# A change to a kernel

A Trainium2 kernel in raw Bass. Each change is traced through the code before it is run; then its result is given, and at the end why.

## The inputs

From the reference program:

~~~python
kernel_name = 'mk_adj_resnorm_d4_adj_r2_5aefa1'
~~~

The reference program's inputs, by name, type and shape:

~~~text
x: float32 [64, 128, 256]
adj: float32 [64, 128, 128]
L0_gnn_W1: float32 [512, 256]
L0_gnn_b1: float32 [512]
L0_gnn_gamma: float32 [512]
L0_gnn_beta: float32 [512]
L0_gnn_W2: float32 [256, 512]
L0_gnn_b2: float32 [256]
L1_gnn_W_qk: float32 [128, 256]
L1_gnn_W_v: float32 [256, 256]
L2_gnn_Wv: float32 [256, 256]
L2_gnn_bv: float32 [256]
L2_gnn_aw: float32 [512, 1]
L2_gnn_ab: float32 [1]
L2_gnn_Wk: float32 [3, 256, 256]
L2_gnn_bk: float32 [3, 256]
L3_gnn_w: float32 [256, 256]
L3_gnn_a: float32 [256]
~~~

## The kernel

This version passes the check below. Parts that the changes do not touch are left out, as marked.

~~~python
import numpy as np
import concourse.bass as bass
from concourse import mybir
from contextlib import ExitStack
F32 = mybir.dt.float32
F16 = mybir.dt.float16
ALU = mybir.AluOpType
ACT = mybir.ActivationFunctionType
AX = mybir.AxisListType
GRAPHS, N, D, H = 64, 128, 256, 512
GP = 4
AFTER = 2
G = GRAPHS // GP
C = GP * N
DT = D // 128
HT = H // 128
# ... lines 17 to 24 left out
def upto(g, per, k):
    return g * per + k
def xcols(g):
    return bass.ds(g * (GP * D), GP * D)
def gcols(g, j):
    return bass.ds(g * (GP * D) + j * D, D)
def acols(g):
    return bass.ds(g * C, C)
def over_groups(eng, step, lead, lag):
    first = 4 if lag else 2
    for g in range(-lead, first):
        step(g, g % 2, lambda k, g=g: 0 <= g + k < G)
    with eng.Fori(first // 2, G // 2 - 1) as pair:
        step(pair * 2, 0, lambda k: True)
        step(pair * 2 + 1, 1, lambda k: True)
    for g in range(G - 2, G + lag):
        step(g, g % 2, lambda k, g=g: 0 <= g + k < G)
def is_first(g):
    return isinstance(g, int) and g == 0
def over_layers(eng, programs, unrolled=False):
    before, drain = None, 0
    for step, lead, lag in programs:
        first = 4 if lag else 2
        for g in range(-2, first):
            if g >= -lead:
                step(g, g % 2, lambda k, g=g: 0 <= g + k < G)
            if 0 <= g + AFTER < drain:
                before(G + g + AFTER, (g + AFTER) % 2, lambda k, g=g: g + AFTER + k < 0)
        if not unrolled:
            with eng.Fori(first // 2, G // 2 - 1) as pair:
                step(pair * 2, 0, lambda k: True)
                step(pair * 2 + 1, 1, lambda k: True)
        for g in range(first if unrolled else G - 2, G):
            step(g, g % 2, lambda k, g=g: 0 <= g + k < G)
        before, drain = step, lag
    for g in range(G, G + drain):
        before(g, g % 2, lambda k, g=g: g + k < G)
def reused(g, back=2):
    return not isinstance(g, int) or g >= back
# ... lines 64 to 66 left out
    return nc.tensor.matmul(out, lhs[0], rhs[0], start=False, stop=stop, **kw)
def build(nc, x, adj, W1, b1, gamma, beta, W2, b2, W_qk, W_v, Wv, bv, aw, ab, Wk, bk, w3, a3, out):
    ctx = ExitStack()
    with ctx:
        def sb(name, shape, dt=F32):
            return ctx.enter_context(nc.sbuf_tensor(name, shape, dt))
        def halves(name, shape):
            return [sb(f"{name}_{s}", shape, F16) for s in ("hi", "lo")]
        K = Parts()
        K.bank = [ctx.enter_context(nc.psum_tensor(f"bank{i}", [128, 512], F32)) for i in range(8)]
        K.x = sb("x_resident", [128, GRAPHS * D])
        K.at = sb("adjT_resident", [128, GRAPHS * N])
        K.asum = sb("adj_row_sums", [128, GRAPHS])
        K.ident = sb("ident", [128, 128])
        K.ident16 = sb("ident16", [128, 128], F16)
        K.ones = sb("ones", [128, 128])
        K.ones16 = sb("ones16", [128, 128], F16)
        K.minus_half = sb("minus_half", [128, GP])
        K.w1 = halves("W1T", [128, DT, H])
        K.w2 = halves("W2T", [128, HT, D + 1])
        K.qkv = halves("qkvT", [128, DT, 2 * QK + D])
        K.wk = halves("Wk", [128, DT, 3 * D + 2])
        K.w3 = halves("w3", [128, DT, D + 1])
        K.b1 = sb("b1_col", [128, HT])
        K.w2beta = sb("W2beta_rows", [128, D])
        K.edge_bias = sb("edge_bias", [128, 1])
        K.b2row = sb("b2_parts", [128, D], F16)
        K.bkrow = sb("bk_parts", [128, D], F16)
        K.xd = x.rearrange("g n d -> n g d")
        K.ad = adj.rearrange("g n e -> n g e")
        K.od = out.rearrange("g n d -> n g d")
# ... lines 98 to 111 stand in the diff
            layers = [layer1(nc, K, ctx, tiles), second]
        layers.append(layer3(nc, K, ctx))
        with nc.Block() as block:
            @block.sync
            def _(sp):
                over_layers(sp, [sync(sp) for sync, _, _, _, _ in layers], unrolled=True)
                sp.wait_ge(K.stored, 16 * (G - 1 + GP))
            @block.tensor
            def _(pe):
                over_layers(pe, [tensor(pe) for _, tensor, _, _, _ in layers])
            @block.scalar
            def _(act):
                over_layers(act, [scalar(act) for _, _, scalar, _, _ in layers])
            @block.vector
            def _(dve):
                over_layers(dve, [vector(dve) for _, _, _, vector, _ in layers])
            @block.gpsimd
            def _(pool):
                over_layers(pool, [gpsimd(pool) for _, _, _, _, gpsimd in layers])
def setup(nc, K, W1, b1, gamma, beta, W2, b2, W_qk, W_v, Wv, bv, aw, ab, Wk, bk, w3, a3):
    ctx = ExitStack()
    with ctx:
        def sb(name, shape, dt=F32):
            return ctx.enter_context(nc.sbuf_tensor(name, shape, dt))
        def sem(name):
            return ctx.enter_context(nc.semaphore(name))
        w1n, w2n = sb("w1n", [128, HT, D]), sb("w2n", [128, DT, H])
        wqn, wvn = sb("wqn", [128, D]), sb("wvn", [128, DT, D])
        gam, bet, gam_s = sb("gam", [128, HT]), sb("bet", [128, HT]), sb("gam_scaled", [128, HT])
        b2n, bkn, bks = sb("b2n", [128, D]), sb("bkn", [128, 3, D]), sb("bk_sums", [128, 3, D])
        l2v, l2k = sb("l2v", [128, DT, D]), sb("l2k", [128, 3, DT, D])
        awb, bvb, abb = sb("awb", [128, 2 * D]), sb("bvb", [128, D]), sb("abb", [128, 1])
        w3n, a3b = sb("w3n", [128, DT, D]), sb("a3b", [128, D])
        w2g, w2b, w2c = sb("w2_gamma", [128, HT, D]), sb("w2_beta", [128, HT, D]), sb("w2_centred", [128, HT, D + 1])
        wkf, w3f = sb("wkf", [128, DT, 3 * D + 2]), sb("w3f", [128, DT, D + 1])
        prod, ssum, edge = sb("prod", [128, 8, D]), sb("ssum", [128, DT, 2]), sb("edge", [128, 4])
# ... lines 148 to 155 left out
        with nc.Block() as block:
# ... lines 157 to 170 left out
            def _(sp):
                sp.dma_start(w2n[:], W2.rearrange("(t p) h -> p t h", p=128)).then_inc(w12_in, 16)
                sp.dma_start(w1n[:], W1.rearrange("(t p) d -> p t d", p=128)).then_inc(w12_in, 16)
                for g in range(2):
                    load_adj(K, sp, g, g)
                for dst, src in rest:
                    sp.dma_start(dst, src).then_inc(rest_in, 16)
                for g in range(2):
                    load_x(K, sp, g, g)
            @block.gpsimd
            def _(pool):
# ... lines 182 to 197 left out
                pool.tensor_tensor(K.w3[1][:], w3f[:], K.w3[0][:], ALU.subtract)
                pool.wait_ge(wk3_hi, 2)
                pool.tensor_tensor(K.wk[1][:], wkf[:], K.wk[0][:], ALU.subtract)
            @block.tensor
            def _(pe):
                pe.wait_ge(const, 4)
                pe.wait_ge(w12_in, 32)
                for h in range(HT):
                    for d in range(DT):
# ... lines 207 to 210 left out
                for d in range(DT):
                    for h in range(HT):
# ... lines 213 to 217 left out
                for h in range(HT):
                    m = pe.matmul(K.bank[6][:, 0:D], K.ones[:], w2g[:, h, :], start=h == 0, stop=h == HT - 1)
                m.then_inc(fold_ps, 1)
                for h in range(HT):
                    m = pe.matmul(K.bank[7][:, 0:D], K.ones[:], w2b[:, h, :], start=h == 0, stop=h == HT - 1)
                m.then_inc(fold_ps, 1)
                pe.wait_ge(rest_in, rest_loaded)
                for d in range(DT):
                    pe.transpose(K.bank[4 + d][:, D:D + 128], wqn[:, d * 128:(d + 1) * 128], K.ident[:])
                    for e in range(DT):
# ... lines 228 to 231 left out
            def _(act):
# ... lines 233 to 239 left out
                for d in range(DT):
                    act.activation(K.w1[0][:, d, :], K.bank[d][:], ACT.Copy, scale=W_SCALE).then_inc(w12_hi, 1)
                act.wait_ge(w2c_ok, HT + 1)
                act.activation(K.w2[0][:], w2c[:], ACT.Copy).then_inc(w12_hi, 1)
                act.wait_ge(const, 9)
                act.activation(bks[:, 2, :], bks[:, 1, :], ACT.Copy, scale=WK_SCALE).then_inc(bk_scaled, 1)
                act.activation(K.b2row[:], b2n[:], ACT.Copy).then_inc(row_hi, 1)
                act.wait_ge(rest_in, rest_loaded)
                act.activation(w3f[:, :, 0:D], w3n[:], ACT.Copy, scale=W3_SCALE).then_inc(wk3_part, 1)
                for c, k in ((0, 2), (D + 2, 1), (2 * D + 2, 0)):
                    act.activation(wkf[:, :, c:c + D], l2k[:, k], ACT.Copy, scale=WK_SCALE).then_inc(wk3_part, 1)
                act.wait_ge(wk3_part, 7)
                act.activation(K.w3[0][:], w3f[:], ACT.Copy).then_inc(wk3_hi, 1)
                act.wait_ge(wT_ps, 3)
                for d in range(DT):
                    act.activation(K.qkv[0][:, d, :], K.bank[4 + d][:, 0:2 * QK + D], ACT.Copy,
                                   scale=W_SCALE).then_inc(qkv_hi, 1)
                act.activation(K.wk[0][:], wkf[:], ACT.Copy).then_inc(wk3_hi, 1)
                act.wait_ge(bk_scaled, 1)
                act.activation(K.bkrow[:], bks[:, 2, :], ACT.Copy).then_inc(row_hi, 1)
            @block.vector
            def _(dve):
# ... lines 262 to 266 left out
                for h in range(HT):
# ... lines 268 to 270 left out
                for h in range(HT):
# ... lines 272 to 274 left out
                dve.wait_ge(w12_hi, DT)
                for d in range(DT):
                    dve.scalar_tensor_tensor(K.w1[1][:, d, :], K.bank[d][:], W_SCALE, K.w1[0][:, d, :],
                                             ALU.mult, ALU.subtract)
# ... lines 279 to 281 left out
                for h in range(HT):
                    dve.tensor_tensor(w2c[:, h, 0:D], w2g[:, h, :], mean[:], ALU.subtract).then_inc(w2c_ok, 1)
                dve.wait_ge(fold_ps, 2)
                dve.tensor_copy(K.w2beta[:], K.bank[7][:, 0:D])
                dve.wait_ge(rest_in, rest_loaded)
                for d in range(DT):
                    dve.tensor_tensor(prod[:, 4 + d, :], w3n[:, d, :], a3b[:], ALU.mult).then_inc(prod_ok, 1)
                for d in range(DT):
                    for s in range(2):
                        dve.tensor_tensor(prod[:, 2 * d + s, :], l2v[:, d, :], awb[:, s * D:(s + 1) * D],
                                          ALU.mult).then_inc(prod_ok, 1)
                for s in range(2):
                    dve.tensor_tensor(prod[:, 6 + s, :], bvb[:], awb[:, s * D:(s + 1) * D],
                                      ALU.mult).then_inc(prod_ok, 1)
                dve.wait_ge(prod_ok, 8)
                for d in range(DT):
                    dve.tensor_reduce(w3f[:, d, D:D + 1], prod[:, 4 + d, :], AX.X, ALU.add).then_inc(wk3_part, 1)
                for d in range(DT):
                    dve.tensor_reduce(ssum[:, d, :], prod[:, 2 * d:2 * d + 2, :], AX.X, ALU.add).then_inc(folding, 1)
                dve.tensor_reduce(edge[:, 0:2], prod[:, 6:8, :], AX.X, ALU.add).then_inc(folding, 1)
                dve.wait_ge(folding, 4)
                dve.tensor_scalar(wkf[:, :, D:D + 2], ssum[:], WK_SCALE, None, ALU.mult).then_inc(wk3_part, 1)
                dve.wait_ge(w12_hi, DT + 1)
                dve.tensor_tensor(K.w2[1][:], w2c[:], K.w2[0][:], ALU.subtract)
                dve.wait_ge(folding, 5)
                dve.tensor_tensor(edge[:, 2:3], edge[:, 0:1], edge[:, 1:2], ALU.add).then_inc(folding, 1)
                dve.wait_ge(folding, 6)
                dve.tensor_tensor(K.edge_bias[:], edge[:, 2:3], abb[:], ALU.add)
                dve.wait_ge(qkv_hi, DT)
                for d in range(DT):
                    dve.scalar_tensor_tensor(K.qkv[1][:, d, :], K.bank[4 + d][:, 0:2 * QK + D], W_SCALE,
                                             K.qkv[0][:, d, :], ALU.mult, ALU.subtract)
                low = slice(32, 33)
                dve.wait_ge(row_hi, 2)
                dve.tensor_tensor(K.b2row[low, :], b2n[low, :], K.b2row[low, :], ALU.subtract)
                dve.tensor_tensor(K.bkrow[low, :], bks[low, 2, :], K.bkrow[low, :], ALU.subtract)
# ... lines 318 to 324 stand in the diff
    ctx = ExitStack()
    with ctx:
        def sb(name, shape, dt=F32):
            return ctx.enter_context(nc.sbuf_tensor(name, shape, dt))
        def sem(name):
            return ctx.enter_context(nc.semaphore(name))
        def halves(name, shape):
            return [sb(f"{name}_{s}", shape, F16) for s in ("hi", "lo")]
        bank = K.bank
        b_adj, b_gram = bank[0], bank[1]
        b_mix, b_hid, b_z = bank[2:4], bank[4:6], bank[6:8]
        adjn = K.adjn
        inc = [sb(f"incT{p}", [128, C], F16) for p in range(2)]
        wcol = halves("wcol", [128, GP])
        cnt, cnt1, rcnt = sb("cnt", [128, GP]), sb("cnt1", [128, GP]), sb("rcnt", [128, GP])
        rcs = halves("rcs", [128, GP])
        incb = [halves(f"incB{p}", [128, C]) for p in range(2)]
        dcl, drc, dpos, dinv = (sb(f"d{i}", [128, GP]) for i in range(4))
# ... lines 343 to 349 stand in the diff
        zf, zn = sb("zf", [128, GP, D + 2]), [sb(f"zn{p}", [128, GP, D]) for p in range(2)]
        zm2, zvar, zrs = sb("zm2", [128, GP]), sb("zvar", [128, GP]), sb("zrs", [128, GP])
        L = norm(nc, ctx, "l0", 2)
        adj_in, x_in, xst, xst_in = K.adj_in, K.x_in, K.xst, K.xst_in
        adjT_ps, adjT_sb, inc_ok, wcol_ok, small, incb_ok = map(
            sem, ("adjT_ps", "adjT_sb", "inc_ok", "wcol_ok", "small", "incb_ok"))
        deg_ps, gram_ps, dinv_ok, dbc_ps, dbc_sb, pf_ok = map(
            sem, ("deg_ps", "gram_ps", "dinv_ok", "dbc_ps", "dbc_sb", "pf_ok"))
        px_ps, px_hi, px_lo = map(sem, ("px_ps", "px_hi", "px_lo"))
        hid_ps, hf_ok, h_hi, h_sq, h_lo, hqs_ok = map(
            sem, ("hid_ps", "hf_ok", "h_hi", "h_sq", "h_lo", "hqs_ok"))
        z_ps, zf_ok, zvar_ok, zrs_ok, zn_ok = map(sem, ("z_ps", "zf_ok", "zvar_ok", "zrs_ok", "zn_ok"))
        y_ps = sem("y_ps")
        dchain = sem("dchain")
        with nc.Block() as block:
            @block.sync
            def _(sp):
                def load(g, p, has):
                    if has(0) and reused(g):
                        sp.wait_ge(adjT_ps, upto(g - 2, 1, 1))
                        load_adj(K, sp, g, p)
# ... lines 371 to 376 stand in the diff
                    pe.wait_ge(adj_in[p], 8 * (g - p) + 16)
                    if reused(g, 1):
                        pe.wait_ge(dbc_sb, upto(g - 1, 1, 1))
                    for j in range(GP):
                        m = pe.transpose(b_adj[:, j * N:(j + 1) * N], adjn[p][:, j, :], K.ident[:])
                    m.then_inc(adjT_ps, 1)
                def hidden(g, p, h):
                    if h == 0:
                        pe.wait_ge(px_lo, upto(g, 2, 2))
                        pe.wait_ge(px_hi, upto(g, 2, 2))
                    if h >= 2 or reused(g, 1):
                        pe.wait_ge(h_hi, upto(g, HT, h - 1))
                        pe.wait_ge(hf_ok, upto(g, HT, h - 1))
                    for d in range(DT):
                        m = triple(nc, b_hid[h % 2][:], [w[:, d, h * 128:(h + 1) * 128] for w in K.w1],
                                   [s[:, d, :] for s in px[p]], start=d == 0, stop=d == DT - 1)
                    m.then_inc(hid_ps, 1)
                def gram(g, p):
                    pe.wait_ge(incb_ok, upto(g, 2, 2))
                    if reused(g, 1):
                        pe.wait_ge(pf_ok, upto(g - 1, 1, 1))
                    for j in range(GP):
                        c = slice(j * N, (j + 1) * N)
                        pe.matmul(b_gram[:, c], inc[p][:, c], incb[p][1][:, c], start=True, stop=False)
                        m = pe.matmul(b_gram[:, c], inc[p][:, c], incb[p][0][:, c], start=False, stop=True)
                    m.then_inc(gram_ps, 1)
                def degree(g, p):
                    pe.wait_ge(wcol_ok, upto(g, 2, 2))
                    pe.wait_ge(inc_ok, upto(g, 1, 1))
                    pe.wait_ge(adjT_sb, upto(g, 1, 1))
                    for j in range(GP):
# ... lines 408 to 418 left out
                def mix_x(g, p, d):
                    if d == 0:
                        pe.wait_ge(xst_in[p], 8 * (g - p) + 16)
# ... lines 422 to 426 left out
                    for j in range(GP):
                        c = slice(j * N, (j + 1) * N)
                        m = pe.matmul(b_mix[d][:, c], xst[p][:, j, d * 128:(d + 1) * 128], pf[p][:, c],
                                      start=True, stop=True)
                    m.then_inc(px_ps, 1)
                def project(g, j):
                    if j >= 2 or reused(g, 1):
                        pe.wait_ge(zf_ok, upto(g, GP, j - 1))
                    for h in range(HT):
                        if j == 0:
                            pe.wait_ge(h_lo, upto(g, HT, h + 1))
                        triple(nc, b_z[j % 2][:, 0:D + 1], [s[:, h, j * N:(j + 1) * N] for s in hs],
                               [w[:, h, :] for w in K.w2], start=h == 0, stop=h == HT - 1)
# ... lines 440 to 444 left out
                def mix_z(g, p, i):
                    if isinstance(g, int) and g == G - 1:
# ... lines 447 to 492 left out
                over_groups(pe, step, 1, 2)
            @block.scalar
            def _(act):
                def hidden(g, h):
                    act.wait_ge(hid_ps, upto(g, HT, h + 1))
                    if reused(g, 1):
                        act.wait_ge(h_lo, upto(g - 1, HT, h + 1))
                        act.wait_ge(h_sq, upto(g - 1, HT, h + 1))
                    act.activation(hf[:, h, :], b_hid[h % 2][:], ACT.Relu, bias=K.b1[:, h:h + 1],
                                   scale=1.0 / W_SCALE).then_inc(hf_ok, 1)
                    if reused(g, 1):
                        act.wait_ge(z_ps, upto(g - 1, GP, GP))
                    act.activation(hs[0][:, h, :], b_hid[h % 2][:], ACT.Relu, bias=K.b1[:, h:h + 1],
                                   scale=1.0 / W_SCALE).then_inc(h_hi, 1)
                def square(g, h):
                    act.wait_ge(hf_ok, upto(g, HT, h + 1))
                    if reused(g, 1):
                        act.wait_ge(hqs_ok, upto(g - 1, 3, 3))
                    act.activation(hq[:, h, :], hf[:, h, :], ACT.Square).then_inc(h_sq, 1)
                def copy_z(g, j):
                    act.wait_ge(z_ps, upto(g, GP, j + 1))
                    if reused(g, 1):
                        act.wait_ge(zn_ok, upto(g - 1, GP, GP))
                    act.activation(zf[:, j, :], b_z[j % 2][:, 0:D + 2], ACT.Copy,
                                   scale=1.0 / W_SCALE).then_inc(zf_ok, 1)
                def copy_degrees(g):
                    act.wait_ge(dbc_ps, upto(g, 1, 1))
                    if reused(g, 1):
                        act.wait_ge(pf_ok, upto(g - 1, 1, 1))
                    act.activation(dbc[:], b_adj[:], ACT.Copy).then_inc(dbc_sb, 1)
                def mixed_high(g, p, d):
                    act.wait_ge(px_ps, upto(g, 2, d + 1))
# ... lines 525 to 535 stand in the diff
                        mixed_high(g, p, 0)
                    if has(-1):
                        copy_z(g - 1, 1)
                    if has(0):
                        mixed_high(g, p, 1)
                    if has(-1):
                        copy_z(g - 1, 2)
                        copy_z(g - 1, 3)
                    if has(0):
                        hidden(g, 0)
                        hidden(g, 1)
                        square(g, 0)
                        hidden(g, 2)
                        square(g, 1)
                        hidden(g, 3)
                        square(g, 2)
                    if has(1):
                        copy_degrees(g + 1)
                    if has(0):
                        square(g, 3)
                    if has(-2):
                        norm_apply(K, L, act, g - 2, p, 0)
                        norm_apply(K, L, act, g - 2, p, 1)
                    if has(2):
                        copy_adj(g + 2)
                    if has(-2):
                        norm_apply(K, L, act, g - 2, p, 2)
                        norm_apply(K, L, act, g - 2, p, 3)
                over_groups(act, step, 2, 2)
            @block.vector
            def _(dve):
                def incidence(g, p):
                    dve.wait_ge(adjT_sb, upto(g, 1, 1))
                    if reused(g):
                        dve.wait_ge(deg_ps, upto(g - 2, 1, 1))
                    dve.tensor_scalar(inc[p][:], K.at[:, acols(g)], 0.0, None, ALU.not_equal).then_inc(inc_ok, 1)
                def edge_weights(g):
                    first = K.at[:, acols(g)].rearrange("p (g n) -> p g n", g=GP)[:, :, 0]
                    if reused(g, 1):
                        dve.wait_ge(deg_ps, upto(g - 1, 1, 1))
                    dve.tensor_scalar(wcol[0][:], first, 1.0, None, ALU.mult).then_inc(wcol_ok, 1)
                    dve.wait_ge(wcol_ok, upto(g, 2, 1))
                    dve.tensor_tensor(wcol[1][:], first, wcol[0][:], ALU.subtract).then_inc(wcol_ok, 1)
                def counts(g, p):
                    dve.wait_ge(inc_ok, upto(g, 1, 1))
                    dve.tensor_reduce(cnt[:], inc[p][:].rearrange("p (g n) -> p g n", g=GP), AX.X,
                                      ALU.add).then_inc(small, 1)
                    dve.wait_ge(small, upto(g, 5, 1))
                    dve.tensor_scalar(cnt1[:], cnt[:], 1.0, 1.0 / CNT_SCALE, ALU.max, ALU.mult).then_inc(small, 1)
                    dve.wait_ge(small, upto(g, 5, 2))
                    dve.reciprocal(rcnt[:], cnt1[:]).then_inc(small, 1)
                    dve.wait_ge(small, upto(g, 5, 3))
                    dve.tensor_copy(rcs[0][:], rcnt[:]).then_inc(small, 1)
                    dve.wait_ge(small, upto(g, 5, 4))
                    dve.tensor_tensor(rcs[1][:], rcnt[:], rcs[0][:], ALU.subtract).then_inc(small, 1)
# ... lines 591 to 597 left out
                def degrees(g):
# ... lines 599 to 611 left out
                    dve.tensor_tensor(dis[1][:], dinv[:], dis[0][:], ALU.subtract).then_inc(dinv_ok, 1)
                def hidden_low(g, h):
                    dve.wait_ge(hf_ok, upto(g, HT, h + 1))
                    dve.wait_ge(h_hi, upto(g, HT, h + 1))
                    if reused(g, 1):
                        dve.wait_ge(z_ps, upto(g - 1, GP, GP))
                    dve.tensor_tensor(hs[1][:, h, :], hf[:, h, :], hs[0][:, h, :],
                                      ALU.subtract).then_inc(h_lo, 1)
# ... lines 620 to 625 left out
                def mixed_low(g, p, d):
                    dve.wait_ge(px_hi, upto(g, 2, d + 1))
                    if reused(g):
                        dve.wait_ge(hid_ps, upto(g - 2, HT, HT))
                    dve.tensor_tensor(px[p][1][:, d, :], b_mix[d][:], px[p][0][:, d, :],
                                      ALU.subtract).then_inc(px_lo, 1)
                def layer_out(g, p, i):
# ... lines 633 to 636 left out
                    dve.scalar_tensor_tensor(L.pre[p][:, 2 * i:2 * i + 2, :].rearrange("p a b -> p (a b)"),
                                             b_mix[i][:], 0.5, K.x[:, bass.ds(g * (GP * D) + i * 2 * D, 2 * D)],
                                             ALU.mult, ALU.add).then_inc(L.pre_ok, 1)
                def hidden_norm(g):
# ... lines 641 to 643 left out
                    dve.scalar_tensor_tensor(zvar[:], zf[:, :, D + 1], W_SCALE / H, zm2[:], ALU.mult,
                                             ALU.subtract).then_inc(zvar_ok, 1)
# ... lines 646 to 670 left out
                    if has(-1):
                        layer_out(g - 1, q, 0)
                        norm_row(L, dve, g - 1, q, 0, 2)
                    if has(1):
                        operator(g + 1, q)
                    if has(-1):
                        layer_out(g - 1, q, 1)
                        norm_row(L, dve, g - 1, q, 1, 2)
                        norm_row(L, dve, g - 1, q, 2, 2)
                        norm_row(L, dve, g - 1, q, 3, 2)
                    if has(2):
                        incidence(g + 2, p)
                        edge_weights(g + 2)
                    if has(-1):
                        norm_variance(L, dve, g - 1, q, 0.25 * EPS)
                    if has(1):
                        mixed_low(g + 1, q, 0)
                        mixed_low(g + 1, q, 1)
                    if has(2):
                        counts(g + 2, p)
                        degrees(g + 2)
                    if has(0):
                        hidden_norm(g)
                    if has(2):
                        scale_incidence(g + 2, p, 0)
                        scale_incidence(g + 2, p, 1)
                over_groups(dve, step, 2, 1)
            @block.gpsimd
            def _(pool):
                def hidden_power(g):
                    pool.wait_ge(zvar_ok, upto(g, 3, 3))
# ... lines 702 to 707 stand in the diff
                        pool.wait_ge(hqs_ok, upto(g, 3, h - 1))
                    elif reused(g, 1):
                        pool.wait_ge(z_ps, upto(g - 1, GP, GP))
                    pool.tensor_tensor((hqs if h == HT - 1 else hqp[:, h - 1, :])[:],
                                       (hq[:, 0, :] if h == 1 else hqp[:, h - 2, :])[:],
# ... lines 713 to 718 stand in the diff
                        hidden_power(g + 1)
                    if has(2):
                        sum_squares(g + 2, 1)
                        sum_squares(g + 2, 2)
                        sum_squares(g + 2, 3)
                over_groups(pool, step, 2, 0)
def norm(nc, ctx, tag, deep=2, tiles=None):
    L = Parts()
    L.deep = deep
    tiles = tiles or ctx
    def sb(name, shape):
        made = [tiles.enter_context(nc.sbuf_tensor(f"{tag}_{name}{i}", shape, F32)) for i in range(deep)]
        return [made[p % deep] for p in range(2)]
    L.pre, L.st = sb("pre", [128, GP, D]), sb("st", [128, GP, 6])
    L.veps, L.rstd, L.nmr = (sb(name, [128, GP]) for name in ("veps", "rstd", "nmr"))
    L.mdiff, L.m2, L.dd, L.msum, L.mneg = (tiles.enter_context(nc.sbuf_tensor(f"{tag}_{name}", [128, GP], F32))
                                           for name in ("mdiff", "m2", "dd", "msum", "mneg"))
    L.pre_ok, L.st_ok, L.agg, L.mean_ok, L.rstd_ok, L.nmr_ok, L.x_new = (
        ctx.enter_context(nc.semaphore(f"{tag}_{name}"))
        for name in ("pre_ok", "st_ok", "agg", "mean_ok", "rstd_ok", "nmr_ok", "x_new"))
    return L
def pre_free(L, dve, g):
    if reused(g, L.deep):
        dve.wait_ge(L.x_new, upto(g - L.deep, GP, GP))
def norm_row(L, dve, g, p, j, per=GP):
    if j % (GP // per) == 0:
        dve.wait_ge(L.pre_ok, upto(g, per, j // (GP // per) + 1))
    if j == 0 and reused(g, L.deep):
        dve.wait_ge(L.mean_ok, upto(g - L.deep, 2, 1))
    dve.bn_stats(L.st[p][:, j, :], L.pre[p][:, j, :]).then_inc(L.st_ok, 1)
def norm_variance(L, dve, g, p, eps):
    dve.wait_ge(L.st_ok, upto(g, GP, GP))
    st = L.st[p]
    dve.tensor_tensor(L.mdiff[:], st[:, :, 1], st[:, :, 4], ALU.subtract).then_inc(L.agg, 1)
    dve.scalar_tensor_tensor(L.m2[:], st[:, :, 2], eps * D, st[:, :, 5], ALU.add, ALU.add).then_inc(L.agg, 1)
    dve.wait_ge(L.agg, upto(g, 4, 1))
    dve.scalar_tensor_tensor(L.dd[:], L.mdiff[:], 0.25, L.mdiff[:], ALU.mult, ALU.mult).then_inc(L.agg, 1)
    dve.wait_ge(L.agg, upto(g, 4, 3))
    if reused(g, L.deep):
        dve.wait_ge(L.rstd_ok, upto(g - L.deep, 1, 1))
    dve.scalar_tensor_tensor(L.veps[p][:], L.m2[:], 1.0 / D, L.dd[:], ALU.mult, ALU.add).then_inc(L.agg, 1)
def norm_scales(K, L, pool, g, p):
    pool.wait_ge(L.st_ok, upto(g, GP, GP))
    pool.tensor_tensor(L.msum[:], L.st[p][:, :, 1], L.st[p][:, :, 4], ALU.add).then_inc(L.mean_ok, 1)
    pool.wait_ge(L.mean_ok, upto(g, 2, 1))
    pool.tensor_tensor(L.mneg[:], L.msum[:], K.minus_half[:], ALU.mult).then_inc(L.mean_ok, 1)
    pool.wait_ge(L.agg, upto(g, 4, 4))
    if reused(g, L.deep):
        pool.wait_ge(L.x_new, upto(g - L.deep, GP, GP))
    pool.tensor_tensor(L.rstd[p][:], L.veps[p][:], K.minus_half[:], ALU.pow).then_inc(L.rstd_ok, 1)
    pool.wait_ge(L.mean_ok, upto(g, 2, 2))
    pool.wait_ge(L.rstd_ok, upto(g, 1, 1))
    pool.tensor_tensor(L.nmr[p][:], L.mneg[:], L.rstd[p][:], ALU.mult).then_inc(L.nmr_ok, 1)
def norm_apply(K, L, act, g, p, j):
    if j == 0:
        act.wait_ge(L.nmr_ok, upto(g, 1, 1))
    act.activation(K.x[:, gcols(g, j)], L.pre[p][:, j, :], ACT.Identity,
                   bias=L.nmr[p][:, j:j + 1], scale=L.rstd[p][:, j:j + 1]).then_inc(L.x_new, 1)
def front(nc, ctx):
# ... lines 778 to 784 stand in the diff
    return F
def front_of(shared, layer):
# ... lines 787 to 793 stand in the diff
    return not isinstance(g, int) or F.made <= g < G + F.ahead
def x_group(K, g):
    return K.x[:, xcols(g - G if isinstance(g, int) and g >= G else g)].rearrange("p (g d) -> p g d", g=GP)
def x_high(K, F, L, act, g, p):
    if isinstance(g, int) and g >= G:
# ... lines 799 to 810 stand in the diff
    for s in range(2):
        sp.wait_ge((F.x_hi, F.x_lo)[s], upto(F.base + g, 1, 1))
# ... lines 813 to 819 stand in the diff
    def sem(name):
        return ctx.enter_context(nc.semaphore(f"l1_{name}"))
    bank = K.bank
    b_xT, b_qkv, b_ak, b_sm = bank[0:2], bank[2:6], bank[6], bank[7]
    L = norm(nc, ctx, "l1", tiles=tiles)
    vqk = [sb(f"vqk{p}", [128, GP, D + 2 * QK + 1]) for p in range(2)]
    ast = [sb(f"adjT{p}", [128, C]) for p in range(2)]
    qa, w = sb("qa", [128, GP, QK]), sb("w", [128, GP])
    wmax, wneg, wexp, wsum = sb("wmax", [GP, 1]), sb("wneg", [GP, 1]), sb("wexp", [GP, N]), sb("wsum", [GP, 1])
    wsc, wrec, wn, wgt = sb("wsc", [GP, 1]), sb("wrec", [GP, 1]), sb("wn", [GP, N]), sb("wgt", [128, GP])
    qkv_ps, qkv_sb, k_one, ak_ps = map(sem, ("qkv_ps", "qkv_sb", "k_one", "ak_ps"))
    a_in = [sem(f"a_in{p}") for p in range(2)]
    qa_ok, w_ok, asum_ok, wT_ps, wmax_ok, wneg_ok, wexp_ok, wrec_ok, wn_ok, wB_ps, wgt_ok = map(
        sem, ("qa_ok", "w_ok", "asum_ok", "wT_ps", "wmax_ok", "wneg_ok", "wexp_ok", "wrec_ok", "wn_ok",
              "wB_ps", "wgt_ok"))
    SC = 1.0 / (W_SCALE * W_SCALE * QK ** 0.5)
    F = front_of(K.F, 1)
    K.qkv_sb, K.asum_ok, K.qa_ok, K.wgt_ok = qkv_sb, asum_ok, qa_ok, wgt_ok
    K.x_new[1], K.scores_after[2] = L.x_new, [(qkv_sb, G * GP)]
    def sync(sp):
        def stage_adj(g, p):
            if reused(g):
                sp.wait_ge(ak_ps, upto(g - 2, 1, 1))
            sp.dma_start(ast[p][:], K.at[:, acols(g)]).then_inc(a_in[p], 16)
        def step(g, p, has):
            if halves_due(F, g + 2):
                transpose_x(F, sp, g + 2, p, (qkv_ps, GP))
            if has(2):
                stage_adj(g + 2, p)
            if is_first(g):
                for first in range(2):
                    load_adj(K, sp, first, first)
        return step, 2, 0
    def tensor(pe):
        def project(g, p, j):
# ... lines 855 to 858 left out
            for d in range(DT):
                m = triple(nc, b_qkv[j][:, 0:2 * QK + D], [s[:, j, d, :] for s in F.xT[p]],
                           [w[:, d, :] for w in K.qkv], start=d == 0, stop=d == DT - 1)
            m.then_inc(qkv_ps, 1)
        def aggregate(g, p):
            pe.wait_ge(a_in[p], 8 * (g - p) + 16)
            pe.wait_ge(qkv_sb, upto(g, GP, GP))
            if isinstance(g, int) and g == 0:
# ... lines 867 to 898 left out
    def scalar(act):
        def copy_qkv(g, p, j):
# ... lines 901 to 904 left out
            act.activation(vqk[p][:, j, 0:D + 2 * QK], b_qkv[j][:, 0:2 * QK + D], ACT.Copy).then_inc(qkv_sb, 1)
# ... lines 906 to 928 left out
    def vector(dve):
# ... lines 930 to 940 left out
        def scores(g, p):
# ... lines 942 to 946 left out
            dve.tensor_scalar(K.asum[:, bass.ds(g * GP, GP)], ak[:, :, QK], 1.0, None,
# ... lines 948 to 1000 left out
def attention_front(nc, K, ctx, layer, width):
    S = Parts()
    S.s_ps, S.s_hi, S.s_lo, S.s_bias, S.sj_ps, S.t_ok, S.e_ok, S.u_ok = (
        ctx.enter_context(nc.semaphore(f"l{layer}_{name}"))
        for name in ("s_ps", "s_hi", "s_lo", "s_bias", "sj_ps", "t_ok", "e_ok", "u_ok"))
    S.s = [ctx.enter_context(nc.sbuf_tensor(f"l{layer}_s_{s}", [128, GP], F16)) for s in ("hi", "lo")]
    S.bias = ctx.enter_context(nc.sbuf_tensor(f"l{layer}_bias", [128, GP], F32))
    S.t = ctx.enter_context(nc.sbuf_tensor(f"l{layer}_t", [128, C], F32))
    S.lr = ctx.enter_context(nc.sbuf_tensor(f"l{layer}_lr", [128, C], F32))
    S.e = ctx.enter_context(nc.sbuf_tensor(f"l{layer}_e", [128, C], F32))
    S.u = ctx.enter_context(nc.sbuf_tensor(f"l{layer}_u", [128, C], F32))
    S.width, S.layer = width, layer
    return S
def node_scores(nc, K, F, S, pe, g, p, b, weights, column):
    if is_first(g):
        for done, count in K.scores_after[S.layer]:
# ... lines 1017 to 1021 left out
    for j in range(GP):
        for d in range(DT):
            m = triple(nc, b[:, j * S.width:(j + 1) * S.width], [s[:, j, d, :] for s in F.xT[p]],
                       [w[:, d, column:column + S.width] for w in weights], start=d == 0, stop=d == DT - 1)
    m.then_inc(S.s_ps, 1)
def split_scores(S, dve, g, b):
# ... lines 1028 to 1033 left out
    dve.tensor_tensor(S.s[1][:], sj, S.s[0][:], ALU.subtract).then_inc(S.s_lo, 1)
# ... lines 1035 to 1043 left out
def layer2(nc, K, ctx):
    def sb(name, shape, dt=F32):
        return ctx.enter_context(nc.sbuf_tensor(f"l2_{name}", shape, dt))
    def sem(name):
        return ctx.enter_context(nc.semaphore(f"l2_{name}"))
    bank = K.bank
    b_xT, b_far, b_near, b_s, b_t = bank[0:2], bank[4], bank[5:8], bank[2], bank[3]
    L, S = norm(nc, ctx, "l2"), attention_front(nc, K, ctx, 2, 2)
    adjn, adj_in = K.adjn, K.adj_in
    before_l2 = 8 * G
    rsum, reps, rinv = sb("rsum", [128, GP]), sb("reps", [128, GP]), sb("rinv", [128, GP])
    tf = sb("tf", [128, C])
    tT = [sb(f"TT{p}", [128, C]) for p in range(2)]
# ... lines 1057 to 1063 left out
    before = (0, -2, -1, 1)
    F = front_of(K.F, 2)
    K.far_ok, K.hr_ok, K.x_new[2] = far_ok, hr_ok, L.x_new
    K.scores_after[3] = [(S.s_lo, G), (S.s_bias, G), (tT_sb, G)]
    def sync(sp):
        def step(g, p, has):
            if has(2) and reused(g + 2):
                sp.wait_ge(S.u_ok, upto(g, 1, 1))
                load_adj(K, sp, g + 2, p)
            if halves_due(F, g + 2):
                transpose_x(F, sp, g + 2, p, (near_ps, GP))
        return step, 0, 0
    def tensor(pe):
        def project_far(g, p, j):
            if j == 0:
                transposed(F, pe, g, p)
            if j == 0 and is_first(g):
                pe.wait_ge(K.qkv_sb, G * GP)
            if j >= 1 or reused(g, 1):
                pe.wait_ge(far_ok, upto(g, GP, j))
            for d in range(DT):
                m = triple(nc, b_far[:, 0:D], [s[:, j, d, :] for s in F.xT[p]],
                           [w[:, d, 0:D] for w in K.wk], start=d == 0, stop=d == DT - 1)
            m.then_inc(far_ps, 1)
        def project_near(g, p, j, n):
            if j == 0:
                transposed(F, pe, g, p)
            if j == 1 and is_first(g):
                pe.wait_ge(K.asum_ok, G)
                pe.wait_ge(K.qa_ok, G)
            if j == 2 and is_first(g):
                pe.wait_ge(K.wgt_ok, G)
            if j == 3 or reused(g, 1):
                pe.wait_ge(hr_ok, upto(g, GP, before[j]))
            for d in range(DT):
                m = triple(nc, b_near[n][:], [s[:, j, d, :] for s in F.xT[p]],
                           [w[:, d, D + 2:3 * D + 2] for w in K.wk], start=d == 0, stop=d == DT - 1)
# ... lines 1101 to 1145 left out
    def scalar(act):
# ... lines 1147 to 1154 left out
        def copy_far(g, j):
# ... lines 1156 to 1158 left out
            act.activation(far[j][:], b_far[:, 0:D], ACT.Copy).then_inc(far_ok, 1)
        def copy_mid(g, j, n):
# ... lines 1161 to 1163 left out
            act.activation(mid[j][:], b_near[n][:, 0:D], ACT.Copy).then_inc(mid_ok, 1)
# ... lines 1165 to 1213 left out
    def vector(dve):
        def residual(g, p, j):
            if j == 0 and is_first(g):
                dve.wait_ge(K.x_new[1], G * GP)
# ... lines 1218 to 1295 left out
def layer3(nc, K, ctx):
    def sb(name, shape, dt=F32):
        return ctx.enter_context(nc.sbuf_tensor(f"l3_{name}", shape, dt))
    def sem(name):
        return ctx.enter_context(nc.semaphore(f"l3_{name}"))
    bank = K.bank
    b_xT, b_s, b_t, b_xw, b_out = bank[0:2], bank[2], bank[3], (bank[4], bank[6]), (bank[7], bank[5])
    L, S = norm(nc, ctx, "l3"), attention_front(nc, K, ctx, 3, 1)
    us = [sb(f"U{p}", [128, C]) for p in range(2)]
# ... lines 1305 to 1309 left out
    F = front_of(K.F, 3)
    def sync(sp):
        def store(g):
            if isinstance(g, int) and g == G - 1:
                for j in range(GP):
                    sp.wait_ge(L.x_new, upto(g, GP, j + 1))
                    sp.dma_start(K.od[:, bass.ds(g * GP + j, 1), :],
                                 K.x[:, gcols(g, j)].rearrange("p (g d) -> p g d", g=1)).then_inc(stored, 16)
            else:
                sp.wait_ge(L.x_new, upto(g, GP, GP))
                sp.dma_start(K.od[:, bass.ds(g * GP, GP), :], x_group(K, g)).then_inc(stored, 16)
        def step(g, p, has):
            if halves_due(F, g + 2):
                transpose_x(F, sp, g + 2, p, (xw_ps, GP))
# ... lines 1324 to 1326 left out
    def tensor(pe):
        def project(g, p, j):
            if j == 0 and is_first(g):
                pe.wait_ge(K.far_ok, G * GP)
            if j == 1 and is_first(g):
                pe.wait_ge(K.hr_ok, G * GP)
            if j >= 2 or reused(g, 1):
                pe.wait_ge(xw_ok, upto(g, GP, j - 1))
            for d in range(DT):
                m = triple(nc, b_xw[j % 2][:, 0:D], [s[:, j, d, :] for s in F.xT[p]],
                           [w[:, d, 0:D] for w in K.w3], start=d == 0, stop=d == DT - 1)
# ... lines 1338 to 1371 left out
    def scalar(act):
        def copy_xw(g, p, j):
# ... lines 1374 to 1376 left out
            act.activation(xw[p][:, j, :], b_xw[j % 2][:, 0:D], ACT.Copy).then_inc(xw_ok, 1)
# ... lines 1378 to 1413 left out
    def vector(dve):
# ... lines 1415 to 1424 left out
        def row_factors(g, p):
# ... lines 1426 to 1428 left out
            dve.scalar_tensor_tensor(rfac[p][:], rrec[:], 1.0 / W3_SCALE, K.asum[:, bass.ds(g * GP, GP)],
                                     ALU.mult, ALU.mult).then_inc(rfac_ok, 1)
        def residual(g, p, j):
            if j == 0 and is_first(g):
                dve.wait_ge(K.x_new[2], G * GP)
# ... lines 1434 to 1490 left out
~~~

## The check

Each version is built for the chip and then run in the instruction-level simulator with its race detector on. The run must end, and the outputs must be finite and agree with the reference within bounds. A version can fail by a data race, a semaphore race, a deadlock, NaN or inf, wrong values, a read of memory that it has not written, or a refusal by the build. The simulator fills memory that was never written with NaN and refuses most reads of bytes that still belong to an earlier tile.

## Change 1, to the kernel above

~~~diff
--- before.py
+++ after.py
@@ -98,14 +98,14 @@
         K.adjn = [sb(f"adj{p}", [128, GP, N]) for p in range(2)]
         K.adj_in, K.x_in, K.xst_in = ([ctx.enter_context(nc.semaphore(f"{name}{p}")) for p in range(2)]
                                       for name in ("adj_in", "x_in", "xst_in"))
+        K.F = front(nc, ctx)
+        K.xst = [half[:].bitcast(F32).rearrange("p (g d) -> p g d", g=GP) for half in K.F.halves]
         with ExitStack() as staged:
-            K.xst = [staged.enter_context(nc.sbuf_tensor(f"x_staged{p}", [128, GP, D], F32)) for p in range(2)]
             setup(nc, K, W1, b1, gamma, beta, W2, b2, W_qk, W_v, Wv, bv, aw, ab, Wk, bk, w3, a3)
             layer0(nc, K)
         graph_layers(nc, K)
 def graph_layers(nc, K):
     with ExitStack() as ctx:
-        K.F = front(nc, ctx)
         K.x_new, K.scores_after = {}, {}
         second = layer2(nc, K, ctx)
         with ExitStack() as tiles:
@@ -318,7 +318,7 @@
 def load_adj(K, sp, g, p):
     sp.dma_start(K.adjn[p][:], K.ad[:, bass.ds(g * GP, GP), :]).then_inc(K.adj_in[p], 16)
 def load_x(K, sp, g, p):
-    sp.dma_start(K.xst[p][:], K.xd[:, bass.ds(g * GP, GP), :]).then_inc(K.xst_in[p], 16)
+    sp.dma_start(K.xst[p], K.xd[:, bass.ds(g * GP, GP), :]).then_inc(K.xst_in[p], 16)
     sp.dma_start(K.x[:, xcols(g)].rearrange("p (g d) -> p g d", g=GP),
                  K.xd[:, bass.ds(g * GP, GP), :]).then_inc(K.x_in[p], 16)
 def layer0(nc, K):
@@ -343,7 +343,8 @@
         dis = halves("dis", [128, GP])
         dbc = sb("dbc", [128, C])
         pf = [sb(f"P{p}", [128, C]) for p in range(2)]
-        px = [halves(f"px{p}", [128, DT, C]) for p in range(2)]
+        px = [[half[:].rearrange("p g d n -> p (g d n)").rearrange("p (d c) -> p d c", d=DT) for half in pair]
+              for pair in K.F.xT]
         hf = sb("hf", [128, HT, C])
         hs = halves("h", [128, HT, C])
         hq, hqp, hqs = sb("hq", [128, HT, C]), sb("hq_partial", [128, 2, C]), sb("hqs", [128, C])
@@ -371,6 +372,13 @@
                         sp.wait_ge(px_ps, upto(g - 2, 2, 2))
                         load_x(K, sp, g, p)
                 over_groups(sp, load, 0, 0)
+                for g in range(2):
+                    for i in range(2):
+                        sp.wait_ge((K.F.x_hi, K.F.x_lo)[i], g + 1)
+                        sp.wait_ge(hid_ps, upto(G - 2 + g, HT, HT))
+                        sp.dma_start(K.F.xT[g][i][:].rearrange("p g d n -> p (g d) n"),
+                                     K.F.xs[g][i].rearrange("p g d -> p (g d)"),
+                                     transpose=True).then_inc(K.F.xT_in[g], 16)
             @block.tensor
             def _(pe):
                 def transpose_adj(g, p):
@@ -525,11 +533,18 @@
                     if reused(g):
                         act.wait_ge(hid_ps, upto(g - 2, HT, HT))
                     act.activation(px[p][0][:, d, :], b_mix[d][:], ACT.Copy).then_inc(px_hi, 1)
+                def first_high(g):
+                    act.wait_ge(px_ps, upto(G - 2 + g, 2, 2))
+                    act.wait_ge(L.x_new, upto(g, GP, GP))
+                    act.activation(K.F.xs[g][0], x_group(K, g), ACT.Copy).then_inc(K.F.x_hi, 1)
                 def copy_adj(g):
                     act.wait_ge(adjT_ps, upto(g, 1, 1))
                     act.activation(K.at[:, acols(g)], b_adj[:], ACT.Copy).then_inc(adjT_sb, 1)
                 def step(g, p, has):
                     q = 1 - p
+                    for first in range(2):
+                        if isinstance(g, int) and g == G - 1 + first:
+                            first_high(first)
                     if has(-1):
                         copy_z(g - 1, 0)
                     if has(0):
@@ -702,6 +717,9 @@
                     if reused(g, 1):
                         pool.wait_ge(zn_ok, upto(g - 1, GP, GP))
                     pool.tensor_tensor(zrs[:], zvar[:], K.minus_half[:], ALU.pow).then_inc(zrs_ok, 1)
+                def first_low(g):
+                    pool.wait_ge(K.F.x_hi, g + 1)
+                    pool.tensor_tensor(K.F.xs[g][1], x_group(K, g), K.F.xs[g][0], ALU.subtract).then_inc(K.F.x_lo, 1)
                 def sum_squares(g, h):
                     pool.wait_ge(h_sq, upto(g, HT, h + 1))
                     if h > 1:
@@ -713,6 +731,9 @@
                                        hq[:, h, :], ALU.add).then_inc(hqs_ok, 1)
                 def step(g, p, has):
                     q = 1 - p
+                    for first in range(2):
+                        if isinstance(g, int) and g == G - 3 + 2 + first:
+                            first_low(first)
                     if has(0):
                         norm_scales(K, L, pool, g, p)
                     if has(1):
@@ -778,7 +799,8 @@
     F = Parts()
     F.x_hi, F.x_lo = (ctx.enter_context(nc.semaphore(f"next_{name}")) for name in ("x_hi", "x_lo"))
     F.xT_in = [ctx.enter_context(nc.semaphore(f"next_xT_in{p}")) for p in range(2)]
-    F.xs = [[ctx.enter_context(nc.sbuf_tensor(f"x{p}_{s}_next", [128, GP, D], F16)) for s in ("hi", "lo")]
+    F.halves = [ctx.enter_context(nc.sbuf_tensor(f"x{p}_halves", [128, 2 * GP * D], F16)) for p in range(2)]
+    F.xs = [[F.halves[p][:, i * GP * D:(i + 1) * GP * D].rearrange("p (g d) -> p g d", g=GP) for i in range(2)]
             for p in range(2)]
     F.xT = [[ctx.enter_context(nc.sbuf_tensor(f"xT{p}_{s}", [128, GP, DT, N], F16)) for s in ("hi", "lo")]
             for p in range(2)]
@@ -787,7 +809,7 @@
     F = Parts()
     F.x_hi, F.x_lo, F.xT_in, F.xs, F.xT = shared.x_hi, shared.x_lo, shared.xT_in, shared.xs, shared.xT
     F.base = (layer - 1) * G
-    F.made = 2 if layer > 1 else 0
+    F.made = 2
     F.ahead = 2 if layer < 3 else 0
     return F
 def halves_due(F, g):
@@ -799,12 +821,12 @@
         act.wait_ge(L.x_new, upto(g - G, GP, GP))
     if reused(F.base + g):
         transposed(F, act, g - 2, p)
-    act.activation(F.xs[p][0][:], x_group(K, g), ACT.Copy).then_inc(F.x_hi, 1)
+    act.activation(F.xs[p][0], x_group(K, g), ACT.Copy).then_inc(F.x_hi, 1)
 def x_low(K, F, pool, g, p):
     pool.wait_ge(F.x_hi, upto(F.base + g, 1, 1))
     if reused(F.base + g):
         transposed(F, pool, g - 2, p)
-    pool.tensor_tensor(F.xs[p][1][:], x_group(K, g), F.xs[p][0][:], ALU.subtract).then_inc(F.x_lo, 1)
+    pool.tensor_tensor(F.xs[p][1], x_group(K, g), F.xs[p][0], ALU.subtract).then_inc(F.x_lo, 1)
 def transposed(F, eng, g, p):
     eng.wait_ge(F.xT_in[p], 16 * (F.base + g - p) + 32)
 def transpose_x(F, sp, g, p, readers):
@@ -813,7 +835,7 @@
         if s == 0 and reused(g):
             sp.wait_ge(readers[0], upto(g - 2, readers[1], readers[1]))
         sp.dma_start(F.xT[p][s][:].rearrange("p g d n -> p (g d) n"),
-                     F.xs[p][s][:].rearrange("p g d -> p (g d)"), transpose=True).then_inc(F.xT_in[p], 16)
+                     F.xs[p][s].rearrange("p g d -> p (g d)"), transpose=True).then_inc(F.xT_in[p], 16)
 def layer1(nc, K, ctx, tiles):
     def sb(name, shape, dt=F32):
         return tiles.enter_context(nc.sbuf_tensor(f"l1_{name}", shape, dt))
~~~

### Trace

1. The hunks in order.
- Hunk 1: `front` is made in the outer context before `setup`, and `K.xst[p]` becomes an F32 view of `K.F.halves[p]`. The staged tensors go.
- Hunk 2: `load_x` uses `K.xst[p]` directly, because it is already an AP.
- Hunk 3: layer 0's `px` becomes a view of `K.F.xT`.
- Hunk 4: layer 0's sync queue gains four transposing DMAs. They wait on `x_hi`, `x_lo` and `hid_ps`, and increment `xT_in[g]`.
- Hunk 5: layer 0's scalar queue gains `first_high`, at steps `G - 1 + first`.
- Hunk 6: layer 0's gpsimd queue gains `first_low`, at steps `G - 3 + 2 + first`.
- Hunk 7: `F.xs` becomes two F16 slices of `F.halves[p]`.
- Hunk 8: `F.made` is 2 for every layer.
- Hunk 9: `[:]` is dropped from uses of `F.xs`.

2. Sizes. `halves[p]` is 2·4·256 = 2048 F16 = 4096 B, which is 1024 F32 = [4, 256]. The view `xst` therefore covers it exactly. `xT[p][i]` is 4·2·128 = 1024 F16, and `px` needs 2·512 = 1024. The shapes fit.

3. Space. Layer 0 loses 8 KiB of staged x and 8 KiB of `px`, and gains 16 KiB of front (8 KiB halves, 8 KiB xT), so its peak does not change. `setup` grows by 8 KiB. Its printed persistent tensors are `x_resident` 64 KiB, `adjT_resident` 32 KiB, weights near 19 KiB, adj 4 KiB and some 4 KiB of small ones. With 16 KiB of front that is about 139 KiB. The printed setup tiles come to about 60 KiB, for about 199 KiB in all. The Trainium skill's SBUF page gives about 208 KiB usable, so the printed lines leave room. Lines 148 to 155 are left out, and no refusal is shown.

4. Operands. `first_high` is an SBUF-to-SBUF Copy on the scalar engine with F32 in and F16 out. `first_low` is a gpsimd subtract with all operands in SBUF. The new DMAs are issued from SP, have a 2-byte dtype and write SBUF, as the DMA page requires of a transpose. All the printed transposing DMAs sit on SP, so no second transposing stream appears.

5. Does `first_high` overwrite staged x that is still being read? For g=0 it waits `px_ps` at upto(14,2,2) = 30, which means both `mix_x` passes of group 14 are complete. Group 14 is the last user of slot 0. For g=1 it waits 32, which is group 15 on slot 1. The last loads of those slots are groups 14 and 15, and PE waited on `xst_in` for them before reading. The wait `L.x_new` at upto(g,4,4), 4 or 8, covers the normalised x it reads. These accesses are ordered.

6. Does `first_high` run twice? `over_groups(act, step, 2, 2)` has lag 2, so `first` is 4. The unrolled start is g = -2..3, the Fori pairs 2..6 cover g = 4..13, and the tail is `range(14, 18)`. The trips g=15 and g=16 are both Python integers. `first_high(0)` runs at 15 and `first_high(1)` at 16, so `x_hi` reaches 2. Its `px_ps` waits of 30 and 32 were already met by `mixed_high(14, ..)` and `mixed_high(15, ..)` earlier on the same queue.

7. Does `first_low` run twice? The guard is `g == G - 3 + 2 + first`, which is 15 for first=0 and 16 for first=1. The driver is `over_groups(pool, step, 2, 0)`. With lag 0, `first` is 2:
- The start is `range(-2, 2)`, g = -2..1.
- The Fori runs pairs 1..6, g = 2..13, and its g is not a Python int, so the guard is false there.
- The tail is `range(G - 2, G + lag)` = `range(14, 16)`, g = 14 and 15.

No call has g=16. `first_low(0)` is emitted at g=15, and `first_low(1)` is never emitted.

8. Who else increments `F.x_lo`? Only `x_low`, and among the printed layers it belongs to the graph layers that take `front_of(K.F, ..)`. Layer 0's Block gives `x_lo` a final value of 1.

9. Who waits on it? The sync tail has `sp.wait_ge((K.F.x_hi, K.F.x_lo)[i], g + 1)`:
- g=0, i=0 waits `x_hi` >= 1, met at scalar trip 15.
- g=0, i=1 waits `x_lo` >= 1, met by `first_low(0)`.
- g=1, i=0 waits `x_hi` >= 2, met at scalar trip 16.
- g=1, i=1 waits `x_lo` >= 2, against a value that stays at 1.

SP stops there.

10. Could the next Block release it? `graph_layers(nc, K)` emits its Block after layer 0's. Layer 0's tensors are released before it, and their space can be reused with no printed semaphore between the two, so the code relies on engines joining at the end of a Block. With that join, the gpsimd queue cannot reach an `x_low` of layer 1 while SP is stuck in layer 0. `made = 2` also makes layer 1 skip groups 0 and 1, so no later code would write the missing `xs[1][1]` for group 1.

11. Can the run reach that wait? `first_low(0)` at pool trip 15 needs scalar trip 15. Scalar trip 14 ends with `norm_apply(12)`, whose factors come from pool trip 12. `square(14, ..)` needs `hqs_ok` of group 13, issued at pool trip 11. `copy_z(13, ..)` needs `zn_ok` of group 12, whose `zrs` comes from pool trip 11. None of these needs pool trip 15, so there is no earlier cycle.

12. Remaining checks. `hid_ps` at upto(14,4,4) = 60 and upto(15,4,4) = 64 covers the last matmul reads of `px[0]` and `px[1]`, so the transposes may overwrite them. `first_low(0)` writes the second half of `halves[0]` after `x_hi`, which the scalar queue raised after its `px_ps` wait. The count of `xT_in[0]`, 32 after two DMAs, fits `transposed` for group 0. `xT_in[1]` would stop at 16.

13. Weighing. The views, sizes and orderings of group 0 close. The certain fault is the missing `first_low(1)`: the guard asks for trip 16 on a queue whose last trip is 15. It does not depend on timing. SP waits for `x_lo` >= 2 at the end of layer 0 and the Block does not end. A failed join, with stale data in `xs[1][1]`, is the only other path, and it is much less likely. The forecast is a hang.

Verdict before the run: it deadlocks (chance of passing: 3 in 100).

### Result

The version deadlocked.

~~~text
DeadlockException: Deadlock detected!
simulate(): machine quiescent with 5 timeline(s) still parked — deadlock:
  Core 0: SP waits for PL, PL waits for SP.
  The program has branches, so an instruction said to be still to come may never run.
  Core 0: SP is stuck at I-321 (EventSemaphore, just before kernel.py:379): next_x_lo (Sem107) is 1 and must be >= 2. PL I-8665 (TensorTensor, kernel.py:829) would add 1, but comes 4 instructions after I-3476, where PL is stuck; 21 more instructions would add to it.
  Core 0: PL is stuck at I-3476 (EventSemaphore, just after kernel.py:792): barrier_Pool_Activation_PE_DVE_SP_gather (Sem96) is 3 and must be >= 4. SP I-3473 (Drain, just before kernel.py:865) would add 1, but comes 3 instructions after I-321, where SP is stuck; 4 more instructions would add to it.
  Core 0: DVE is stuck at I-3472 (EventSemaphore, just before kernel.py:992): barrier_Pool_Activation_PE_DVE_SP_release (Sem97) is 0 and must be >= 1. PL I-3477 (EventSemaphore, just before kernel.py:829) would add 4, but comes 1 instruction after I-3476, where PL is stuck; 1 more instruction would add to it.
  Core 0: PE is stuck at I-3470 (EventSemaphore, just before kernel.py:65): barrier_Pool_Activation_PE_DVE_SP_release (Sem97) is 0 and must be >= 1. PL I-3477 (EventSemaphore, just before kernel.py:829) would add 4, but comes 1 instruction after I-3476, where PL is stuck; 1 more instruction would add to it.
  ... the rest is left out
~~~

## Trying a fix

Step 7 found this fault and step 9 its wait: SP's `next_x_lo` is 1 and must be >= 2, because `first_low(1)` needs pool trip 16. PL, at the barrier with 3 of 4, can offer only a later layer's increment. The pool driver must supply trip 16; lag 1 adds it.

~~~diff
--- before.py
+++ after.py
@@ -743,5 +743,5 @@
                         sum_squares(g + 2, 2)
                         sum_squares(g + 2, 3)
-                over_groups(pool, step, 2, 0)
+                over_groups(pool, step, 2, 1)
 def norm(nc, ctx, tag, deep=2, tiles=None):
     L = Parts()
~~~

With lag 1 the tail is g = 14, 15, 16, and trips 2 and 3 move from the Fori to the unrolled start, so no group is lost or repeated. At g=16 `has(0)`, `has(1)` and `has(2)` are false, leaving only `first_low(1)`. Its `x_hi` count of 2 comes at the start of scalar trip 16, which needs no later pool work. `x_lo` then ends at 2 and `xT_in[1]` at 32. Left-out lines of the graph layers remain the main risk. Chance of passing: 88 in 100.

The patched version passed the check.

The pass confirms that the missing gpsimd trip was the only fault that the check sees: `x_lo` now meets SP's second wait on it, and the run ends with values in bounds (the patched version was not run on a chip). It cures the fault and keeps every part of the change; it gives up only the looping of trips 2 and 3 of the gpsimd queue, now unrolled. Untried: the guard `g == G - 2 + first`, whose trips 14 and 15 the old driver already had.

## Why change 1 failed

A wait for at least a count needs increments that add up to it, all emitted and all reachable without passing the wait. Before the change, lag 0 was enough, because no gpsimd work of layer 0 came after its last group, and layer 1 made its own halves with `F.made` at 0. A chip would hang too, since the Trainium skill's hang page names unsatisfiable semaphore waits as a cause (not run).

The trace in hindsight. The forecast of a hang was right. Steps 7 to 9 decided it, and they hold. Step 1 numbers nine hunks where the diff prints eleven, because its hunks 6 and 9 each join two. Step 10 inferred the join at the end of a Block from tensor release; the message's gather barrier at 3 of 4 now shows it, and step 13's doubt about a failed join is closed. Step 3's space estimate rested partly on left-out lines; the simulator was reached, so space did not stop the build. The pass of the patched version bears out the orderings of steps 5, 11 and 12 as far as the check sees.

To carry over. When a change hangs one-off work on a trip number inside a step function, run that engine's own driver with its own lead and lag, and check that the trip exists as a Python integer on that queue and that the emitted increments reach every new wait.
